# A change to a kernel

A Trainium2 kernel in raw Bass. Each change is traced through the code before it is run; then its result is given, and at the end why.

## The inputs

The reference program's inputs, by name, type and shape:

~~~text
L0_attn_x: float32 [2, 1024, 128]
L0_attn_W_Q: float32 [128, 128]
L0_attn_W_KV: float32 [128, 256]
L0_attn_W1: float32 [128, 128]
L0_attn_b1: float32 [128]
L0_attn_W2: float32 [128, 128]
L0_attn_b2: float32 [128]
L0_ffn_n1_w: float32 [128]
L0_ffn_n2_w: float32 [128]
L0_ffn_wq: float32 [128, 128]
L0_ffn_wk: float32 [128, 128]
L0_ffn_wv: float32 [128, 128]
L0_ffn_wo: float32 [128, 128]
L0_ffn_qn_w: float32 [8]
L0_ffn_kn_w: float32 [8]
L0_ffn_gate_w: float32 [4, 128]
L0_ffn_e0_up: float32 [256, 128]
L0_ffn_e0_down: float32 [128, 256]
L0_ffn_e1_w1: float32 [256, 128]
L0_ffn_e1_w2: float32 [256, 128]
L0_ffn_e1_down: float32 [128, 256]
L0_ffn_e2_l1: float32 [256, 128]
L0_ffn_e2_l2: float32 [256, 256]
L0_ffn_e2_l3: float32 [256, 256]
L0_ffn_e2_l4: float32 [128, 256]
L0_ffn_e3_down: float32 [128, 128]
L0_ffn_e3_up: float32 [256, 128]
L0_ffn_e3_out: float32 [128, 256]
L1_attn_W_K: float32 [16, 64, 128]
L1_attn_W_Q: float32 [16, 64, 128]
L1_attn_W_V: float32 [16, 64, 128]
L1_attn_W_O: float32 [128, 1024]
L1_ffn_Wg: float32 [128, 8]
L1_ffn_W11: float32 [8, 128, 256]
L1_ffn_W12: float32 [8, 128, 256]
L1_ffn_W2: float32 [8, 256, 128]
~~~

## The kernel

This version passes the check below. Parts that the changes do not touch are left out, as marked.

~~~python
from contextlib import ExitStack
import numpy as np
import concourse.bass as bass
from concourse import mybir
F32 = mybir.dt.float32
F32R = mybir.dt.float32r
I32 = mybir.dt.int32
U32 = mybir.dt.uint32
ALU = mybir.AluOpType
ACT = mybir.ActivationFunctionType
AX = mybir.AxisListType
P = 128
B, S, D = 2, 1024, 128
NT = B * S // P
TB = S // P
NC = B * S // 512
LN_EPS = 1e-5
RMS_EPS = 1.1920929e-07
MASKED = -1e30
LR = 1e-3
CS = 64
CHUNKS = S // CS
SWEEPS = 5
CONVERGED = 2.0 ** -11
H0, HD0 = 16, 8
HG = 4
QM = 24
M_ZERO = 32
# ... lines 29 to 31 left out
SLOTS = TILES1 * P
assert TILES1 * P >= 2 * B * S + E1 * (P - 1)
W0_PARTS = [("wq_ttt", 128), ("wk_ttt", 128), ("wv_ttt", 128), ("w1", 128), ("w2", 128), ("w2t", 128),
            ("b1_rows", 128), ("b2_rows", 128), ("b1_col", 1), ("b2_col", 1), ("n1", 1), ("n2", 1),
            ("qn", 8), ("kn", 8), ("wqkv", 384), ("wo", 128), ("gate", 4),
            ("e0_up", 256), ("e0_down", 256), ("e1_w1", 256), ("e1_w2", 256), ("e1_down", 256),
            ("e2_l1", 256), ("e2_l2", 512), ("e2_l3", 512), ("e2_l4", 256),
            ("e3_down", 128), ("e3_up", 256), ("e3_out", 256)]
W1_PARTS = [("wq", H1 * HD1), ("wk", H1 * HD1), ("wv", H1 * HD1), ("wo", H1 * HD1), ("gate", E1),
            ("w11", E1 * HID), ("w12", E1 * HID), ("w2", E1 * HID)]
def offsets(parts):
    at, out = 0, {}
    for name, n in parts:
        out[name] = (at, at + n)
        at += n
    return out, at
# ... lines 48 to 50 left out
    def __init__(self, sem, names):
        self.sem, self.names = sem, list(names)
        self.per_trip = len(self.names)
        self.index = {n: i + 1 for i, n in enumerate(self.names)}
    def at(self, name, trip, back=0):
        return trip * self.per_trip + (self.index[name] + self.per_trip * (1 - back))
def program(nc, x_in, w0_in, w1_in, out):
    with ExitStack() as ctx:
        def sb(name, shape, dt=F32):
            return ctx.enter_context(nc.sbuf_tensor(name, shape, dt))
        def sem(name):
            return ctx.enter_context(nc.semaphore(name))
        PS = ctx.enter_context(nc.psum_tensor("PS", [P, 8, 512], F32))
        by_expert = nc.dram_tensor("by_expert", (SLOTS, D), F32).ap()
        expert_out = nc.dram_tensor("expert_out", (SLOTS, D), F32).ap()
        X = sb("X", [P, NT, D])
        XT = sb("XT", [P, B * S + CS])
# ... lines 68 to 81 left out
        HI = pe_[:, :, :, :].rearrange("p h m n -> p (h m n)").rearrange("p (t n) -> p t n", t=NT)
        ZT = pe_[:, 2:4, :, :]
        QZ, SZ = (pe_[:, 2 * a:2 * a + 2, :, :].rearrange("p h m n -> p (h m) n") for a in range(2))
# ... lines 85 to 99 left out
        with nc.sbuf_tensor("qta", [P, HG, S], F32R) as qta, nc.sbuf_tensor("qtb", [P, HG, S], F32R) as qtb:
# ... lines 101 to 104 left out
        with ExitStack() as early:
            def sb0(name, shape, dt=F32):
                return early.enter_context(nc.sbuf_tensor(name, shape, dt))
# ... lines 108 to 122 left out
            STN = 3 * P + 2 * P + 2
# ... lines 124 to 134 left out
            XN = sb0("XN", [P, NT, D])
# ... lines 136 to 140 left out
        def area(n):
            taken[0] += n
            assert taken[0] <= 14336, taken
            return arena[:, taken[0] - n:taken[0]]
        QKV = area(NT * 3 * D).rearrange("p (t n) -> p t n", t=NT)
        LO = area(NT * 2 * D).rearrange("p (t n) -> p t n", t=NT)
# ... lines 147 to 154 left out
        def head_parts(name):
            return sb(name, [P, B * 2 * S], F32R).rearrange("p (b h n) -> p b h n", b=B, h=2)
        QA, KA, KB = (head_parts(n) for n in ("QA", "KA", "KB"))
        RAW = sb("RAW", [P, 2, S])
        VS = sb("VS", [P, B, TB, P])
        WOZ = sb("WOZ", [P, H1, D])
        NPROB = 3
        PN = sb("PN", [P, NPROB, S])
        PTB = sb("PTB", [P, 8 * 512])
        Z1 = sb("Z1", [P, 2, 512])
        mask_row = sb("mask_row", [P, S])
        NM = sb("NM", [P, 2 * TB])
        SM = sb("SM", [P, 2, 2 * TB])
        RS = sb("RS", [P, 2 * TB])
        XM = sb("XM", [P, NT, D])
        HB = sb("HB", [P, 4, 2 * P])
        YS = sb("YS", [P, 4 * D])
        lower = lr_mask
        sel = lr_mask_h[:, :].rearrange("p (t e) -> p t e", e=8)
        offs = wqkv_n[:, 256:256 + TILES1].bitcast(I32)
        idx = wqkv_n[:, 296:296 + 2 * NT].bitcast(U32).rearrange("p (t k) -> p t k", k=2)
        w_two = wqkv_n[:, 328:328 + 2 * NT].rearrange("p (t k) -> p t k", k=2)
        scr = ots[:, :, :].rearrange("p a n -> p (a n)")
        XGT, TH = scr[:, 0:512], scr[:, 512:1024].rearrange("p (j n) -> p j n", j=2)
        GV = wqkv_n[:, 0:2 * P]
        lo_ = W1_AT["wo"][0]
        XGS = W1[:, lo_:lo_ + 1024].rearrange("p (m c n) -> p m c n", m=2, c=4)
        lo_ = W1_AT["w11"][0]
        WST = W1[:, lo_:lo_ + 8 * 3 * HID].rearrange("p (j n) -> p j n", j=8)
        YG = [XM, W1[:, lo_:lo_ + NT * D].rearrange("p (t d) -> p t d", t=NT)]
        def w0(name, lo=0, hi=None):
            a, b = W0_AT[name]
            return W0[:, a + lo:(b if hi is None else a + hi)]
        def w1(name, lo=0, hi=None):
            a, b = W1_AT[name]
            return W1[:, a + lo:(b if hi is None else a + hi)]
# ... lines 191 to 194 left out
        N_CONST = 1
# ... lines 196 to 209 left out
            def pe(self, chunk, name, sweep=None):
                if name in self.pe0:
                    return chunk * self.tm + (2 + self.pe0.index(name))
                if name in self.pes:
                    return chunk * self.tm + sweep * len(self.pes) + (2 + len(self.pe0) + self.pes.index(name))
                return (chunk + 1) * self.tm + 1
            def dv(self, chunk, name, sweep=None):
                if name in self.dv0:
                    return chunk * self.td + (2 + self.dv0.index(name))
                if name in self.dvs:
                    return chunk * self.td + sweep * len(self.dvs) + (2 + len(self.dv0) + self.dvs.index(name))
                return chunk * self.td + (2 + len(self.dv0) + self.sweeps * len(self.dvs) + self.dv1.index(name))
            def dv_before(self, chunk, sweep):
                return chunk * self.td + sweep * len(self.dvs) + (1 + len(self.dv0))
            def ac(self, chunk, sweep=None):
                return chunk * self.ta + (2 if sweep is None else sweep + 3)
# ... lines 226 to 229 left out
        SWEEP_B = [(c, j) for c in range(2) for j in range(4 * c + 4)]
        NB = len(SWEEP_B)
        LAST = [3, NB - 1]
        TRIPS = B * H0 // HG
# ... lines 234 to 238 left out
        TURN_BANK = 7
        def turned(kind, half):
            return [(kind, half)] + [("copy", kind, half, h) for h in range(HG)]
# ... lines 242 to 258 left out
        def train(q):
            steps = [("t", q, "base")]
            for k in range(SWEEPS):
                steps += [("t", q, "zc", k)]
                steps += [("t", q, "kvn")] if k + 1 == SWEEPS else []
                steps += [("t", q, "y", k), ("t", q, "ds", k), ("t", q, "dc", k)]
            return steps + [("t", q, "up")]
        def merge(turns, **streams):
            left = {name: list(items) for name, items in streams.items()}
            order = [left[name].pop(0) for name in turns]
            assert not any(left.values())
            return order
        SLOT = merge(("stsftssfffffsstttffstfssfstsffftffffsftftfsstssftfsstftssftfstfftsfsttfsstsfstffffftfffts"
                 "ftftsssftfsssfstfstfstsffststfsstfstfssftsffstsfstfftsffsstssfsftfssfsstffttfstfffttfstfs"), t=train(1) + train(0), f=FIRST0, s=SECOND0)
        SLOT_HEAD = merge(("fttftffffffftfffffffftfffftffftfftffftffffffffffffftfftfftfftffftfftfftfftffttfftfftfftfff"
                 "fft"), t=train(0), f=FIRST0)
        SLOT_TAIL = merge(("ssttssstsstsssstssssstssssstsstsststsssststststssstssssstststsssstssssstssssstssststs"), t=train(1), s=SECOND0)
        for half, last in ((0, ("st", 3, HG - 1)), (1, ("st", NB - 1, HG - 1))):
            assert SLOT.index(("tq2", half)) > SLOT.index(last)
        def is_turn(r):
            return r[0] in ("tk", "tq", "tq2", "to")
# ... lines 280 to 303 left out
        UPDATE = ["w1", "b1", "b1c", "w2", "b2", "b2c"]
        tpe, tact, tdve = [], [], []
        for q in range(2):
            tpe += [(q, "base")]
            tdve += [(q, n) for n in ("zbt", "zb", "vbt", "vb")]
            for k in range(SWEEPS):
# ... lines 310 to 313 left out
                tdve += ([(q, "z", k)] if k else []) + [(q, n, k) for n in ("st", "sm")]
                tdve += [] if k else [(q, "cd"), (q, "cm")]
                tdve += [(q, n, k) for n in ("dyt", "u", "dym", "d", "g3", "dz")] + [(q, "g1") if last else (q, "g2", k)]
                tdve += [] if k else [(q, "cc"), (q, "co")]
# ... lines 318 to 323 left out
        def unit(name, blocks, rhs, then, dst):
            units.append((name, blocks, rhs, then, dst))
        HU = {}
        def slot(name):
            HU.setdefault(name, len(HU))
            return HU[name]
        def layer(tag, wname, k_blocks, m_blocks, src, then):
            for m in range(m_blocks):
                blocks = [w0(wname, kb * 128 * m_blocks + m * 128, kb * 128 * m_blocks + m * 128 + 128)
                          for kb in range(k_blocks)]
                rhs = [None] * k_blocks if src is None else [slot((src, kb)) for kb in range(k_blocks)]
                unit((tag, m), blocks, rhs, then, slot((tag, m)) if then != "none" else None)
# ... lines 336 to 353 left out
        DOWN = {0: ("e0_down", "e0h"), 1: ("e1_down", "e1v"), 2: ("e2_l4", "e2c"), 3: ("e3_out", "e3b")}
# ... lines 355 to 358 left out
        for kind, u in seq0:
# ... lines 360 to 366 left out
        def unit_freed(u):
            then = units[u][3]
            return (m0_act, ("u", u)) if then == "gelu" else (m0_dve, ("sg", u) if then == "silu" else ("tm", u))
        def two(name):
            return sem(name + "_0"), sem(name + "_1")
        ROUNDS = B * H1 // 2
        TURNS = [(u, k) for u in range(2 * TB) for k in range((u // 2 + 4) // 4)]
        GROUPS = [range(0, 4), range(4, 6), range(6, 8)]
        GROUP_OF = {i: g for g, tiles_ in enumerate(GROUPS) for i in tiles_}
        PAIRS = range(0, TB, 2)
        S_BANK = [u % 4 if u < 8 else 2 * (u % 2) for u in range(2 * TB)]
        S_AFTER = {0: (14,), 1: (14,), 2: (15,), 3: (15,), 8: (4, 5), 9: (6, 7)}
        S_AFTER.update({u: (u - 4,) for u in range(4, 8)})
        S_AFTER.update({u: (u - 2,) for u in range(10, 16)})
        Z_BANK = 6
        RING = (4, 5, 7)
        def steps1(text):
            steps = []
            for word in text.split():
                name = word.rstrip("'+")
                kind = name.rstrip("0123456789.")
                late = word.count("'") - word.count("+")
                steps.append(((kind,) + tuple(int(n) for n in name[len(kind):].split(".")), late))
            return steps
        PE1 = steps1("S0 T14.1' md0' S1 q1+ T13.1' S2 mt0 S3 T15.0' k0+ T14.0' q0+ S4 T15.1' mu1 T1.0 S5 T0.0 pv2' "
                     "T2.0 S6 T3.0 mu0 S7 k1+ gate0+ T5.0 S8 T4.0 T6.0 v1+ S9 mu2 S10 w6' T7.0 w4' S11 T8.0 T8.1 pv0 "
                     "T9.1 T9.0 T10.1 S12 gate1 T10.0 mu3 T11.0 S13 v0+ w0 w2 T11.1 S14 T13.0 S15 T12.1 T12.0 pv1")
        DVE1 = steps1("mx13' x0' tc11.1' x2' mx14' mx15' cm0' ql1 zc1' cm1' mx0 mx1 qr1+ kd1 mx2 gate1 kr0+ mx3 tc15.1' "
                     "cm2' mh1 mx5 tc0.0 mx4 tc1.0 ql0+ zc2' cm3' cm4' cm5' mx6 mh0 mx7 mx8 tc6.0 kd0+ gate0+ mx9 mh2 "
                     "x6' cm7' mx10 x4' cm6' mx11 tc9.1 tc9.0 mx12 gate2 mh3")
        ACT1 = steps1("ex14' tc12.1' tc14.1' ex15' my0' tc13.1' mc0 tc15.0' ex0 gate0 tc14.0' ex1 qr0+ mg1 ex2 ex3 ex4 "
                     "ex5 tc3.0 tc2.0 mg0 ex6 kr1+ tc5.0 ex7 tc4.0 ex8 vc1+ mg2 ex9 tc7.0 tc8.1 tc8.0 ex10 ex11 tc10.1 "
                     "zc0 tc10.0 mg3 tc11.0 ex12 vc0+ ex13 tc13.0 tc12.0")
        POOL1 = steps1("kh1' qh1' kh0 qh0 kl0 kl1' send0")
        MOE_FROM, BATCHES = 4, TILES1 // 4
        ROUTER_STEPS = 2
        MOE = ("mt", "mc", "mu", "mg", "mh", "md", "my")
        ONCE = {"send": range(MOE_FROM - B, MOE_FROM), "cm": (ROUNDS - 1,)}
        def rounds(steps):
            for slot in range(-1, ROUNDS + 1):
                for item, late in steps:
                    r = slot - late
                    if item[0] == "gate":
                        if r == 0:
                            yield item, r
                    elif item[0] in ONCE:
                        if r in ONCE[item[0]]:
                            yield item, r
                    elif item[0] in MOE:
                        if 0 <= r - MOE_FROM < BATCHES:
                            yield item, r
                    elif 0 <= r < ROUNDS:
                        yield item, r
        scored, turned, weighed, added, staged1 = (
            sem("l1_scores"), sem("l1_turned"), sem("l1_pv"), sem("l1_out_products"), sem("l1_qkv_products"))
        score_max, low_q, dup_k, out_added = (
            sem("l1_max"), sem("l1_q_low"), sem("l1_k_doubled"), sem("l1_out_added"))
        score_exp = sem("l1_exp")
        turned_a, turned_v, z_a, z_v, raw_a, raw_v, val_a, val_v = (
            sem("l1_turned_by_act"), sem("l1_turned_by_dve"), sem("l1_z_by_act"), sem("l1_z_by_dve"),
            sem("l1_raw_by_act"), sem("l1_raw_by_dve"), sem("l1_v_by_act"), sem("l1_v_by_dve"))
        high_q, high_k, low_k = sem("l1_q_high"), sem("l1_k_high"), sem("l1_k_low")
        gl_taken, prefix_made, prefix_taken = (
            sem("l1_gate_logits_taken"), sem("l1_prefix_made"), sem("l1_prefix_taken"))
        chosen, routed = sem("l1_experts_chosen"), sem("l1_tokens_placed")
        tok_turned, up_made, down_made = sem("m1_tokens_turned"), sem("m1_up"), sem("m1_down")
        gate_tanh, hid_made = sem("m1_gate_tanh"), sem("m1_hidden")
        tok_a, tok_v, out_a, out_v = (
            sem("m1_tokens_by_act"), sem("m1_tokens_by_dve"), sem("m1_out_by_act"), sem("m1_out_by_dve"))
        slots_cleared, y_stored, half_combined = (
            sem("m1_slots_cleared"), sem("m1_out_stored"), sem("m1_half_combined"))
        combined = two("m1_combined")
        weights_in, tokens_in = two("m1_weights_in"), two("m1_tokens_in")
        dispatched = [sem(f"m1_dispatched_{k}") for k in range(2)]
        fetched = [sem(f"m1_fetched_{k}") for k in range(2)]
        done1 = {}
        def counts(steps, **signals):
            n = {}
            for item, r in rounds(steps):
                if item[0] == "gate" or item[0] in ONCE:
                    continue
                s = signals[item[0]]
                if item[0] == "mh":
                    n[s.name] = n.get(s.name, 0) + 1
                    done1[("mh", item[1], "g"), r] = (s, n[s.name])
                if item[0] == "x":
                    for part in ("r", 0, 1, 2):
                        n[s.name] = n.get(s.name, 0) + 1
                        done1[("x", item[1], part), r] = (s, n[s.name])
                n[s.name] = n.get(s.name, 0) + 1
                done1[item, r] = (s, n[s.name])
        counts(PE1, S=scored, T=turned, pv=weighed, w=added, q=staged1, k=staged1, v=staged1,
               mt=tok_turned, mu=up_made, md=down_made)
        counts(DVE1, mx=score_max, ql=low_q, kd=dup_k, x=out_added, tc=turned_v, zc=z_v, qr=raw_v, kr=raw_v, vc=val_v,
               mh=hid_made, mc=tok_v, my=out_v)
        counts(ACT1, ex=score_exp, tc=turned_a, zc=z_a, qr=raw_a, kr=raw_a, vc=val_a,
               mg=gate_tanh, mc=tok_a, my=out_a)
        counts(POOL1, qh=high_q, kh=high_k, kl=low_k)
        done1[("gl", 0), 0] = (gl_taken, 1)
        done1[("gl", 1), 0] = (prefix_taken, 1)
        ring_bank, ring_before, in_ring = {}, {}, []
        for item, r in rounds(PE1):
            if item[0] in ("T", "w", "q", "k", "v", "gate", "mt", "mu", "md"):
                ring_bank[item, r] = RING[len(in_ring) % len(RING)]
                ring_before[item, r] = in_ring[-len(RING)] if len(in_ring) >= len(RING) else None
                taker = {"T": "tc", "w": "x", "q": "qr", "k": "kr", "v": "vc", "gate": "gl", "mt": "mc", "mu": "mh", "md": "my"}[item[0]]
                in_ring.append(((taker,) + item[1:], r))
        def after(e, item, r):
            if r >= (MOE_FROM if item[0] in MOE else 0):
                s, n = done1[item, r]
                e.wait_ge(s, n)
        def after_ring(e, item, r):
            if ring_before[item, r] is not None:
                after(e, *ring_before[item, r])
        def after_all(e, items, r):
            last = {}
            for item in items:
                s, n = done1[item, r]
                last[s.name] = max(last.get(s.name, (0, s))[0], n), s
            for n, s in last.values():
                e.wait_ge(s, n)
        pe_all = pe_[:, :, :, :].rearrange("p h m n -> p (h m n)")
        def half_of(g, r):
            return (ROUNDS_PER * r + g) % 2
        ROUNDS_PER = len(GROUPS)
        def probs(g, r):
            n = 512 if g == 0 else 256
            return (pe_all, PTB[:, :])[half_of(g, r)].rearrange("p (h j n) -> p h j n", h=2, n=n)
        def columns(i):
            return slice((i - GROUPS[GROUP_OF[i]][0]) * P, (i - GROUPS[GROUP_OF[i]][0] + 1) * P)
        def prob_rows(u, r):
            return PN[:, (2 * TB * r + u) % NPROB, 0:(u // 2 + 1) * P]
        def scores_of(u):
            w = (u // 2 + 1) * P
            banks = PS[:, S_BANK[u]:S_BANK[u] + (w + 511) // 512, :]
            return banks.rearrange("p a n -> p (a n)")[:, 0:w]
        def turned_to(u, k, r):
            i, h = u // 2, u % 2
            n = min(4, i + 1 - 4 * k)
            return (probs(GROUP_OF[i], r)[:, h, 4 * k:4 * k + n, columns(i)],
                    PS[:, ring_bank[("T", u, k), r], 0:n * P].rearrange("p (j n) -> p j n", j=n))
        def z_to(g, r):
            n = len(GROUPS[g]) * P
            return Z1[:, half_of(g, r), 0:n], PS[:, Z_BANK, 0:n]
        def raw_to(kind, c, r):
            return RAW[:, ("q", "k").index(kind), 512 * c:512 * (c + 1)], PS[:, ring_bank[(kind, c), r], :]
        def values_to(c, r):
            return (VS[:, r % 2, 4 * c:4 * c + 4, :],
                    PS[:, ring_bank[("v", c), r], :].rearrange("p (t n) -> p t n", t=4))
        def tokens_to(r):
            return XGT, PS[:, ring_bank[("mt", 0), r], :]
        def out_to(r):
            return YS[:, :], PS[:, ring_bank[("md", 0), r], :]
        def batch(r):
            return r - MOE_FROM
        def head_rows(h):
            return slice(h * HD1, (h + 1) * HD1)
# ... lines 524 to 542 left out
        def parity(sweep):
            return (sweep + SWEEPS) % 2
        def chunk_before(q):
            return (0, 0) if q else (1, 1)
        def of_batch(b):
            return slice(b * TB, (b + 1) * TB)
        def head_half(v, b):
            return v[:, b * TB * 32:(b + 1) * TB * 32]
        def head_factors(b):
            def heads_of(lo, hi):
                return QKV[:, of_batch(b), lo:hi].rearrange("p t (h e) -> p t h e", e=HD0)
            inverse = head_half(hss, b).rearrange("p (t h) -> p t h", t=TB).unsqueeze(3).broadcast_to([P, TB, 32, HD0])
            weights = [w0(n).unsqueeze(1).unsqueeze(1).broadcast_to([P, TB, H0, HD0]) for n in ("qn", "kn")]
            return [(heads_of(0, 2 * D), inverse), (heads_of(0, D), weights[0]), (heads_of(D, 2 * D), weights[1])]
        def wait(e, steps, name, trip, back=0):
            e.wait_ge(steps.sem, steps.at(name, trip, back))
        def tiles(ap, t, n=1):
            return ap[:, bass.ds(t, n), :]
        block = ctx.enter_context(nc.Block())
        @block.sync
        def _(sp):
# ... lines 564 to 568 left out
            sp.wait_ge(s0_pe.sem, s0_pe.at(("to", 1), TRIPS - 1))
            for lo, hi in ((0, W1_AT["wv"][1]), W1_AT["gate"]):
                sp.dma_start(W1[:, lo:hi], w1_in[:, lo:hi]).then_inc(w1_loaded, 16)
            sp.wait_ge(wo_zero, 1)
            for lo in range(0, TILES1, H1):
                n = min(H1, TILES1 - lo)
                sp.dma_start(by_expert[lo * P:(lo + n) * P, :].rearrange("(j p) d -> p j d", p=P), WOZ[:, 0:n, :])\
                    .then_inc(slots_cleared, 16)
            sp.wait_ge(slots_cleared, 48)
# ... lines 578 to 586 left out
            for n in range(BATCHES):
                r = MOE_FROM + n
                after(sp, ("md", 0), r - 2)
                for j in range(4):
                    at = sp.value_load(offs[0:1, 4 * n + j:4 * n + j + 1], min_val=0, max_val=(E1 - 1) * HID)
                    sp.dma_start(WST[:, 4 * (n % 2) + j, :].rearrange("p (a n) -> p a n", a=3),
                                 experts_in[:, :, bass.ds(at, HID)]).then_inc(weights_in[n % 2], 16)
                if n == 0:
                    for k in range(2):
                        sp.wait_ge(dispatched[k], 16 * NT)
                after(sp, ("mt", 0), r - 2)
                sp.dma_start(XGS[:, n % 2, :, :], by_expert[4 * n * P:4 * (n + 1) * P, :].rearrange("(c p) d -> p c d", p=P))\
                    .then_inc(tokens_in[n % 2], 16)
                if n:
                    after(sp, ("my", 0), r - 1)
                    sp.dma_start(expert_out[4 * (n - 1) * P:4 * n * P, :].rearrange("(c p) d -> p c d", p=P),
                                 YS[:, :].rearrange("p (c d) -> p c d", c=4)).then_inc(y_stored, 16)
            after(sp, ("my", 0), MOE_FROM + BATCHES - 1)
            sp.dma_start(expert_out[4 * (BATCHES - 1) * P:SLOTS, :].rearrange("(c p) d -> p c d", p=P),
                         YS[:, :].rearrange("p (c d) -> p c d", c=4)).then_inc(y_stored, 16)
            for b in range(B):
# ... lines 608 to 611 left out
        def _(pool):
            count = [0]
            def link(ins):
                count[0] += 1
                ins.then_inc(pool_chain, 1)
                pool.wait_ge(pool_chain, count[0])
# ... lines 618 to 644 left out
            def ttt(run):
                with pool.Fori(0, CHUNKS) as c:
                    pool.wait_ge(run.mm, c * run.tm + 1)
                    src = XT[:, 0:B * S].rearrange("p (b s) -> p b s", b=B)[:, :, bass.ts(c, CS)]
                    pool.tensor_copy(xc[:, :, :], src).then_inc(run.staged, 1)
            pool.wait_ge(xt_done[0], NC)
# ... lines 651 to 655 left out
            def heads(ap, b, g, off):
                v = ap[:, b * TB:(b + 1) * TB, bass.ds(g * (HG * HD0) + off, HG * HD0)]
                return v.rearrange("p t (h e) -> p t h e", h=HG)
            def put(tm, at):
                return tm.rearrange("p t (h n) -> p t h n", h=HG)[:, :, :, at:at + HD0]
            def tokens(q, pair):
                p, back = chunk_before(q)
                wait(pool, t_pe, (p, "kvn"), pair, back)
                at = pair * (2 * CS) + (q + 1) * CS
                for e in range(B):
                    ins = pool.tensor_copy(xc[:, e, :], XT[:, bass.ds(at + e * S, CS)])
                ins.then_inc(t_pool.sem, 1)
            def keys(trip, b, g):
                wait(pool, f0_pe, ("tk", 1), trip, 1)
                pool.tensor_copy(put(tmk, 0), heads(QKV, b, g, D))
                pool.tensor_copy(put(tmk, HD0), heads(LO, b, g, D))
                pool.tensor_copy(put(tmk, 2 * HD0), heads(QKV, b, g, D)).then_inc(s0_keys, 1)
            def queries(b, g):
                tmq = tmqs[:, b, :, :]
                pool.tensor_copy(put(tmq, 0), heads(QKV, b, g, 0))
                pool.tensor_copy(put(tmq, HD0), heads(QKV, b, g, 0))
                pool.tensor_copy(put(tmq, 2 * HD0), heads(LO, b, g, 0))
                pool.memset(tmq.rearrange("p t (h n) -> p t h n", h=HG)[:, :, :, QM:QM + 1], 0.0)\
                    .then_inc(s0_queries, 1)
            def values(trip, b, g):
                wait(pool, s0_pe, ("pv", NB - 1), trip, 1)
                pool.tensor_copy(put(tmv, 0), heads(QKV, b, g, 2 * D)).then_inc(s0_values, 1)
            def diagonals(trip, some):
                for n in some:
                    wait(pool, s0_act, ("ex", n, HG - 1), trip)
                    block = pe_[:, :, n % 2, 0:P]
                    pool.affine_select(out=block, in_=block, compare_op=ALU.is_ge, fill=0.0, base=0,
                                       pattern=[[0, HG], [1, P]], channel_multiplier=-1).then_inc(s0_masked, 1)
            def slot(s, before, b, g, more):
                values(before, b, g)
                tokens(1, before)
                diagonals(before, DIAG0[0:4])
                if more:
                    keys(s + 1, b, g + 1)
                    wait(pool, f0_pe, ("tq2", 1), before)
                    queries(b, g + 1)
                tokens(0, s)
                diagonals(before, DIAG0[4:8])
# ... lines 699 to 712 left out
            for i in range(TRIPS // 2 - 1):
                slot(i * 2 + 1, i * 2, 0, i, True)
                slot(i * 2 + 2, i * 2 + 1, 1, i, True)
            slot(TRIPS - 1, TRIPS - 2, 0, TRIPS // 2 - 1, False)
            values(TRIPS - 1, 1, TRIPS // 2 - 1)
            tokens(1, TRIPS - 1)
            diagonals(TRIPS - 1, DIAG0)
            pool.wait_ge(ttt_flag, 1)
            settled = pool.value_load(flag_i[0:1, 0:1], min_val=0, max_val=1)
            with pool.If(settled == 0):
                ttt(ttt_full)
            with pool.Else():
                pool.nop()
            pool.wait_ge(m0_pe.sem, m0_pe.at(seq0[-1], NC - 1))
            pool.wait_ge(m0_dve.sem, m0_dve.at(dve0[-1], NC - 1))
            pool.wait_ge(xt_ps[1], NC)
            link(pool.memset(mask_row[:, :], 0.0))
            last = mask_row[:, S - P:S]
            link(pool.affine_select(out=last, in_=last, compare_op=ALU.is_ge, fill=MASKED, base=0,
                                    pattern=[[-1, P]], channel_multiplier=1))
            link(pool.memset(lower[:, :], 1.0))
            link(pool.affine_select(out=lower[:, :], in_=lower[:, :], compare_op=ALU.is_ge, fill=0.0, base=-1,
                                    pattern=[[1, P]], channel_multiplier=-1))
            for h in range(2):
                link(pool.memset(KB[head_rows(1 - h), :, h, :].bitcast(F32), 0.0))
            def send(b):
                pool.wait_ge(routed, 1)
                pool.wait_ge(slots_cleared, 48)
                for t in range(TB * b, TB * (b + 1)):
                    for k in range(2):
                        if t:
                            pool.wait_ge(dispatched[k], 16 * t)
                        pool.indirect_dma_start(
                            by_expert[:, :], bass.IndirectOffsetOnAxis(idx[:, t, k:k + 1], 0), XM[:, t, :], None,
                            bounds_check=SLOTS - 1, oob_is_err=False).then_inc(dispatched[k], 16)
                for k in range(2):
                    pool.wait_ge(dispatched[k], 16 * TB * (b + 1))
            for item, r in rounds(POOL1):
                kind = item[0]
                if kind == "send":
                    after(pool, *last)
                    send(r - ONCE[kind][0])
                    continue
                last = item, r
                c, b = item[1], r % 2
                cols = slice(512 * c, 512 * (c + 1))
                if kind == "qh":
                    after(pool, ("qr", c), r)
                    after(pool, ("S", 15), r - 2)
                    for h in range(2):
                        ins = pool.tensor_copy(QA[head_rows(h), b, h, cols], RAW[head_rows(h), 0, cols])
                    ins.then_inc(high_q, 1)
                elif kind == "kh":
                    after(pool, ("kr", c), r)
                    after(pool, ("S", 15), r - 2)
                    for h in range(2):
                        ins = pool.tensor_copy(KA[head_rows(h), b, h, cols], RAW[head_rows(h), 1, cols])
                    ins.then_inc(high_k, 1)
                elif kind == "kl":
                    after(pool, ("kh", c), r)
                    for h in range(2):
                        rows = head_rows(h)
                        ins = pool.tensor_tensor(KB[rows, b, h, cols], RAW[rows, 1, cols],
                                                 KA[rows, b, h, cols].bitcast(F32), ALU.subtract)
                    ins.then_inc(low_k, 1)
                if (item, r) == (("kl", 1), 0):
                    after(pool, ("kl", 1), 0)
                    pool.memset(WOZ[:, :, :], 0.0).then_inc(wo_zero, 1)
                    pool.wait_ge(wo_zero, 1)
            after(pool, *last)
            pool.wait_ge(y_stored, 16 * BATCHES)
            for t in range(NT):
                for k in range(2):
                    if t:
                        pool.wait_ge(fetched[k], 16 * t)
                    pool.indirect_dma_start(YG[t // TB][:, 2 * (t % TB) + k, :], None, expert_out[:, :],
                                            bass.IndirectOffsetOnAxis(idx[:, t, k:k + 1], 0),
                                            bounds_check=SLOTS - 1, oob_is_err=False).then_inc(fetched[k], 16)
        @block.scalar
        def _(act):
            act.sem_inc(f0_act.sem, f0_act.per_trip)
            act.sem_inc(s0_act.sem, s0_act.per_trip)
            act.sem_inc(m0_act.sem, m0_act.per_trip)
            act.sem_inc(t_act.sem, t_act.per_trip)
            act.sem_inc(ttt_full.th, 1)
            act.wait_ge(const_ready, N_CONST)
            def norm(layer):
                act.wait_ge(ln_var[layer], NT)
                act.activation(sd[:, :], mv[:, :, 1], ACT.Sqrt, bias=eps[:, 0:1]).then_inc(ln_sd[layer], 1)
                for c in range(NC):
                    act.wait_ge(xt_ps[layer], c + 1)
                    act.copy(XT[:, c * 512:(c + 1) * 512], PS[:, c, :]).then_inc(xt_done[layer], 1)
            norm(0)
            act.wait_ge(rms_ss[0], NT)
            act.activation(rms_sd[:, :], ssq[:, :], ACT.Sqrt, bias=eps[:, 1:2], scale=1.0 / D)\
                .then_inc(rms_sq[0], 1)
            act.wait_ge(ln_done[0], NT + 1)
            def evict(ts):
                for t in ts:
                    act.wait_ge(qkv_ps, t + 1)
                    act.activation(QKV[:, t, :], PS[:, 4 + t % 4, 0:3 * D], ACT.Copy, scale=rms_r[:, t:t + 1])\
                        .then_inc(qkv_done, 1)
            def square(b):
                act.wait_ge(qkv_done, TB * (b + 1))
                act.activation(LO[:, of_batch(b), :], QKV[:, of_batch(b), 0:2 * D], ACT.Square).then_inc(hsq, 1)
            def root(b):
                act.wait_ge(hsum, b + 1)
                act.activation(head_half(hsd, b), head_half(hss, b), ACT.Sqrt, bias=eps[:, 1:2], scale=1.0 / HD0)\
                    .then_inc(hroot, 1)
# ... lines 822 to 830 left out
            def ttt(run):
                with act.Fori(0, CHUNKS) as c:
                    act.wait_ge(run.mm, run.pe(c, "kv"))
                    act.copy(kv[:, :, :], PS[:, 0, :].rearrange("p (a n) -> p a n", a=4)).then_inc(run.th, 1)
                    with act.Fori(0, run.trips) as trip:
                        for par in range(2):
                            sweep = trip * 2 + par
                            act.wait_ge(run.ew, run.dv(c, "z", sweep))
                            act.activation(th[:, :, :], zh[:, :, :], ACT.Tanh).then_inc(run.th, 1)
# ... lines 840 to 895 left out
            for c in range(NC):
                act.wait_ge(xf_ps, c + 1)
                act.activation(XT[:, c * 512:(c + 1) * 512], PS[:, c, :], ACT.Copy, scale=w0("n2"))\
                    .then_inc(xf_cp, 1)
            def gate(layer, experts):
                act.wait_ge(gl_sub[layer], 1)
                act.activation(ge[:, :, 0:experts], lg[:, :, 0:experts], ACT.Exp).then_inc(gl_exp[layer], 1)
            gate(0, E0)
            with act.Fori(0, NC) as c:
                for u, (name, _, _, then, dst) in enumerate(units):
# ... lines 906 to 914 left out
            for item, r in rounds(ACT1):
# ... lines 916 to 946 left out
                elif kind == "vc":
# ... lines 948 to 951 left out
                    act.activation(dst, src, ACT.Copy).then_inc(val_a, 1)
                elif kind == "gate":
                    gate(1, E1)
                elif kind == "mc":
                    after(act, ("mt", 0), r)
# ... lines 957 to 973 left out
        def _(dve):
            count = [0]
            def link(ins):
                count[0] += 1
                ins.then_inc(dve_chain, 1)
                dve.wait_ge(dve_chain, count[0])
# ... lines 980 to 983 left out
            def norm(layer):
# ... lines 985 to 992 left out
                link(dve.reciprocal(rstd[:, :], sd[:, :]))
                to = XM if layer else XN
                for t in range(NT):
                    dve.tensor_scalar(to[:, t, :], X[:, t, :], mv[:, t, 0:1], rstd[:, t:t + 1], ALU.subtract,
                                      ALU.mult).then_inc(ln_done[layer], 1)
                dve.wait_ge(ln_done[layer], NT)
            def rms(which):
                squares = LO[:, :, 0:D]
                for t in range(NT):
                    dve.tensor_tensor_reduce(squares[:, t, :], XN[:, t, :], XN[:, t, :], 1.0, 0.0, ALU.mult, ALU.add,
                                             ssq[:, t:t + 1]).then_inc(rms_ss[which], 1)
# ... lines 1004 to 1016 left out
            def head_sums(b):
                dve.wait_ge(hsq, b + 1)
                dve.tensor_reduce(head_half(hss, b).rearrange("p (t h) -> p t h", t=TB),
                                  LO[:, of_batch(b), :].rearrange("p t (h e) -> p t h e", e=HD0), AX.X, ALU.add)\
                    .then_inc(hsum, 1)
# ... lines 1022 to 1093 left out
            def train_step(trip, q, name, k=None):
                def on(dep, *a):
                    wait(dve, t_dve, (q, dep) + a, trip)
                def done(ins):
                    ins.then_inc(t_dve.sem, 1)
# ... lines 1099 to 1124 left out
                elif name == "y":
                    wait(dve, t_pe, (q, "yt", k), trip)
                    if k == 0:
                        on("cm")
                    done(dve.scalar_tensor_tensor(gd[:, 0, :], PS[:, 1, 0:P], 1.0 / D, vb[:, 0, :], ALU.mult,
                                                  ALU.subtract))
# ... lines 1131 to 1140 left out
                elif name == "dc":
# ... lines 1142 to 1152 left out
                    if k == 0:
                        on("cm")
                        done(check_bounds())
                        on("cc")
                        done(check_keep())
                elif name == "up":
                    for dst, bank, lo, hi, by in ((ST_W1, 0, 0, P, -LR), (ST_B1, 0, P, 2 * P, -LR / 2),
# ... lines 1160 to 1164 left out
                        done(dve.scalar_tensor_tensor(dst, PS[:, bank, lo:hi], by, dst, ALU.mult, ALU.add))
            def check_difference(last=False):
                ins = dve.tensor_tensor(grc[:, 6:8, :], gr[:, 1, 1:3, :], gr[:, 0, 1:3, :], ALU.subtract)
                if last:
                    return ins
                ins.then_inc(t_dve.sem, 1)
            def check_maxima():
                return dve.tensor_reduce(cmax[:, :], grc[:, 4:8, :], AX.X, ALU.max, apply_absolute_value=True)
            def check_bounds():
                return dve.scalar_tensor_tensor(cin[:, :], cmax[:, 0:2], CONVERGED, cmax[:, 2:4], ALU.mult, ALU.is_ge)
            def check_keep():
                return dve.tensor_tensor(okay[:, :], okay[:, :], cin[:, :], ALU.min)
            def next_g1():
                return dve.scalar_tensor_tensor(g1[:, :], PS[:, 1, 2 * P:3 * P], 1.0, lr_mask_h[:, :], ALU.add,
                                                ALU.mult)
# ... lines 1180 to 1183 left out
            def slot(order, s, before, b, g):
                kta_, tmq = kta[:, b, :], tmqs[:, b, :, :]
                for r in order:
# ... lines 1187 to 1214 left out
                    elif r[0] == "to":
# ... lines 1216 to 1219 left out
                        wait(dve, s0_dve, ("rc", c), before)
                        dst = Z0[:, (1 - b) * TB + 4 * c:(1 - b) * TB + 4 * c + 4, bass.ds(g * (HG * HD0), HG * HD0)]
                        dve.tensor_tensor(dst.rearrange("p t (h e) -> p t h e", h=HG),
                                          ov[:, :, 0:HD0].rearrange("p (i h) n -> p i h n", i=4),
# ... lines 1224 to 1274 left out
            dve.tensor_tensor(X[:, :, :], X[:, :, :], XN[:, :, :], ALU.add).then_inc(x_plus, 1)
            def gate(layer, experts, wts):
                n = experts
                l, e_, p_ = lg[:, :, 0:n], ge[:, :, 0:n], gp[:, :, 0:n]
                dve.wait_ge(gl_ps[layer], 1)
                bank = ring_bank[("gate", 0), 0] if layer else 6
                ps = PS[:, bank, 0:NT * n].rearrange("p (t e) -> p t e", e=n)
                if layer == 0:
# ... lines 1283 to 1292 left out
                def rows(v):
                    return v.unsqueeze(2).broadcast_to([P, NT, n])
# ... lines 1295 to 1309 left out
                    def other(k):
                        return p_[:, :, f:f + 1].broadcast_to([P, NT, k])
# ... lines 1312 to 1340 left out
            def placement():
# ... lines 1342 to 1355 left out
                dve.wait_ge(prefix_made, 1)
                bank = ring_bank[("gate", 1), 0]
                link(dve.tensor_copy(pos, PS[:, bank, 0:NT * E1].rearrange("p (t e) -> p t e", e=E1)))
                link(dve.tensor_copy(run[:, 0, 8:8 + NT, :], PS[:, bank, NT * E1:2 * NT * E1]
# ... lines 1360 to 1389 left out
                yield
                link(dve.tensor_scalar(idx[:, :, :].rearrange("p t k -> p k t"), two_of[:, 0:2, :], 1.0, float(SLOTS - 1),
                                       ALU.subtract, ALU.min))
                yield
# ... lines 1394 to 1409 left out
                dve.sem_inc(routed, 1)
            for _ in gate(0, E0, wt0):
                pass
            dve.wait_ge(x_plus, 1)
            with dve.Fori(0, NC) as c:
                for kind, u in seq0:
                    if kind == "dn":
                        bank = 6 + dn_order.index(u) % 2
                        wait(dve, m0_pe, ("dn", u), c)
                        for i in range(4):
                            if u != dn_order[0]:
                                wait(dve, m0_dve, ("ac", dn_order[dn_order.index(u) - 1], i), c)
                            xs = X[:, bass.ds(c * 4 + i, 1), M_ZERO:D]
                            dve.scalar_tensor_tensor(
                                xs, PS[:, bank, i * P:i * P + D - M_ZERO].unsqueeze(1),
                                wt0[:, u, bass.ds(c * 4 + i, 1)], xs, ALU.mult, ALU.add).then_inc(m0_dve.sem, 1)
                        continue
                    then = units[u][3]
# ... lines 1428 to 1438 left out
            norm(1)
            router, held = gate(1, E1, wt1), True
            halves = [0]
            for item, r in rounds(DVE1):
                kind = item[0]
                if kind == "gate":
                    held = False
                elif kind == "cm":
                    for t in (2 * item[1], 2 * item[1] + 1):
                        after(dve, ("x", t % TB // 2 * 2), ROUNDS - 2 + t // TB)
                        for k in range(2):
                            dve.wait_ge(fetched[k], 16 * (t + 1))
# ... lines 1451 to 1542 left out
        def _(pe):
# ... lines 1544 to 1547 left out
            def turn(layer, src, ready, done, first_bank=0):
                for t in range(NT):
                    if ready is not None:
                        pe.wait_ge(ready, t + 1)
                    ins = pe.transpose(PS[:, first_bank + t // 4, (t % 4) * P:(t % 4 + 1) * P], src[:, t, :],
                                       ident[:, :])
                    if t % 4 == 3:
                        ins.then_inc(done, 1)
# ... lines 1556 to 1563 left out
            def mm(*args, **kw):
                return pe.matmul(*args, skip_group_check=True, **kw)
            def ttt(run):
                def ps(bank, k):
                    return PS[:, bank, k * P:(k + 1) * P]
                xcv = xc[:, :, :].rearrange("p b s -> p (b s)")
                with pe.Fori(0, CHUNKS) as c:
# ... lines 1571 to 1581 left out
                    with pe.Fori(0, run.trips) as trip:
                        for par in range(2):
# ... lines 1584 to 1592 left out
                            mm(ps(1, 0), ST_W2, s_t, start=True, stop=False)
                            mm(ps(1, 1), s_t, ST_W2, start=False, stop=False).then_inc(run.mm, 1)
                            pe.wait_ge(run.ew, run.dv(c, "g2", sweep))
                            mm(ps(1, 0), dyo, g2[:, :], start=False, stop=False)
                            mm(ps(1, 1), g2[:, :], dyo, start=False, stop=True).then_inc(run.mm, 1)
                            pe.wait_ge(run.ew, run.dv(c, "dy", sweep))
                            mm(ps(0, 3), dyt, dyt, start=True, stop=True)
                            mm(ps(1, 2), dyt, ST_W2T, start=True, stop=False).then_inc(run.mm, 1)
                            pe.wait_ge(run.ew, run.dv(c, "g3", sweep))
                            mm(ps(1, 2), g3[:, :], s_tm, start=False, stop=True).then_inc(run.mm, 1)
                    pe.wait_ge(run.ew, run.dv_before(c, run.sweeps))
                    dy, dz, s_tm = gr[:, 1, 1, :], gr[:, 1, 2, :], sl[:, 1, :]
# ... lines 1605 to 1611 left out
            def train_step(trip, q, name, k=None):
                def ps(bank, i):
                    return PS[:, bank, i * P:(i + 1) * P]
                def on(dep, *a):
                    wait(pe, t_dve, (q, dep) + a, trip)
# ... lines 1617 to 1651 left out
                elif name == "dc":
                    on("g3", k)
                    mm(ps(0, 3), g3[:, :], s_tm, start=False, stop=True).then_inc(t_pe.sem, 1)
                    if k + 1 < SWEEPS:
                        mm(ps(1, 2), s_t, s_t, start=True, stop=True).then_inc(t_pe.sem, 1)
# ... lines 1657 to 1670 left out
            def keys_values():
                xcv = xc[:, :, :].rearrange("p b s -> p (b s)")
                wk, wv = w0("wk_ttt"), w0("wv_ttt")
                mm(PS[:, 1, 0:P], wk, xcv, start=True, stop=True)
                mm(PS[:, 1, P:2 * P], xcv, wk, start=True, stop=True)
                mm(PS[:, 1, 2 * P:3 * P], wv, xcv, start=True, stop=True)
                return mm(PS[:, 1, 3 * P:4 * P], xcv, wv, start=True, stop=True)
# ... lines 1678 to 1807 left out
            pe.wait_ge(xf_cp, NC)
            def gate(layer, weights, experts, bank):
                for t in range(NT):
                    ins = pe.matmul(PS[:, bank, t * experts:(t + 1) * experts], XT[:, t * P:(t + 1) * P], weights,
                                    start=True, stop=True)
                ins.then_inc(gl_ps[layer], 1)
# ... lines 1814 to 1970 left out
def pack(parts, made):
    cols = []
    for name, n in parts:
        a = np.asarray(made[name], np.float32).reshape(P, n)
        cols.append(a)
    return np.ascontiguousarray(np.concatenate(cols, axis=1))
def blocks_of(wt):
    k, n = wt.shape
    return wt.reshape(k // P, P, n).transpose(1, 0, 2).reshape(P, -1)
# ... lines 1980 to 2002 left out
def kernel(**inputs):
    from concourse import bacc
    from concourse.bass_utils import run_bass_kernel_spmd
    x, w0, w1 = layout(inputs)
    nc = bacc.Bacc("TRN2", target_bir_lowering=False, num_devices=1)
    args = [nc.dram_tensor(n, a.shape, F32, kind="ExternalInput").ap()
            for n, a in (("x", x), ("w0", w0), ("w1", w1))]
    out = nc.dram_tensor("out", (B * S, D), F32, kind="ExternalOutput").ap()
    program(nc, *args, out)
    r = run_bass_kernel_spmd(nc, [{"x": x, "w0": w0, "w1": w1}], core_ids=[0])
    return r.results[0]["out"].reshape(B, S, D)
~~~

## The check

Each version is built for the chip and then run in the instruction-level simulator with its race detector on. The run must end, and the outputs must be finite and agree with the reference within bounds. A version can fail by a data race, a semaphore race, a deadlock, NaN or inf, wrong values, a read of memory that it has not written, or a refusal by the build. The simulator fills memory that was never written with NaN and refuses most reads of bytes that still belong to an earlier tile.

## Change 1, to the kernel above

~~~diff
--- before.py
+++ after.py
@@ -397,11 +397,12 @@
         ACT1 = steps1("ex14' tc12.1' tc14.1' ex15' my0' tc13.1' mc0 tc15.0' ex0 gate0 tc14.0' ex1 qr0+ mg1 ex2 ex3 ex4 "
                      "ex5 tc3.0 tc2.0 mg0 ex6 kr1+ tc5.0 ex7 tc4.0 ex8 vc1+ mg2 ex9 tc7.0 tc8.1 tc8.0 ex10 ex11 tc10.1 "
                      "zc0 tc10.0 mg3 tc11.0 ex12 vc0+ ex13 tc13.0 tc12.0")
-        POOL1 = steps1("kh1' qh1' kh0 qh0 kl0 kl1' send0")
+        POOL1 = steps1("kh1' qh1' send1 kh0 qh0 kl0 kl1' send0")
         MOE_FROM, BATCHES = 4, TILES1 // 4
         ROUTER_STEPS = 2
         MOE = ("mt", "mc", "mu", "mg", "mh", "md", "my")
-        ONCE = {"send": range(MOE_FROM - B, MOE_FROM), "cm": (ROUNDS - 1,)}
+        SENDS = {(("send", 0), 2): range(0, 12), (("send", 1), 3): range(12, 16),
+                 (("send", 0), 3): range(16, 28), (("send", 1), 4): range(28, 32)}
         def rounds(steps):
             for slot in range(-1, ROUNDS + 1):
                 for item, late in steps:
@@ -409,8 +410,11 @@
                     if item[0] == "gate":
                         if r == 0:
                             yield item, r
-                    elif item[0] in ONCE:
-                        if r in ONCE[item[0]]:
+                    elif item[0] == "send":
+                        if (item, r) in SENDS:
+                            yield item, r
+                    elif item[0] == "cm":
+                        if r == ROUNDS - 1:
                             yield item, r
                     elif item[0] in MOE:
                         if 0 <= r - MOE_FROM < BATCHES:
@@ -443,7 +447,7 @@
         def counts(steps, **signals):
             n = {}
             for item, r in rounds(steps):
-                if item[0] == "gate" or item[0] in ONCE:
+                if item[0] in ("gate", "send", "cm"):
                     continue
                 s = signals[item[0]]
                 if item[0] == "mh":
@@ -735,23 +739,21 @@
                                     pattern=[[1, P]], channel_multiplier=-1))
             for h in range(2):
                 link(pool.memset(KB[head_rows(1 - h), :, h, :].bitcast(F32), 0.0))
-            def send(b):
+            def send(some):
                 pool.wait_ge(routed, 1)
                 pool.wait_ge(slots_cleared, 48)
-                for t in range(TB * b, TB * (b + 1)):
-                    for k in range(2):
-                        if t:
-                            pool.wait_ge(dispatched[k], 16 * t)
-                        pool.indirect_dma_start(
-                            by_expert[:, :], bass.IndirectOffsetOnAxis(idx[:, t, k:k + 1], 0), XM[:, t, :], None,
-                            bounds_check=SLOTS - 1, oob_is_err=False).then_inc(dispatched[k], 16)
-                for k in range(2):
-                    pool.wait_ge(dispatched[k], 16 * TB * (b + 1))
+                for n in some:
+                    t, k = n // 2, n % 2
+                    if t:
+                        pool.wait_ge(dispatched[k], 16 * t)
+                    pool.indirect_dma_start(
+                        by_expert[:, :], bass.IndirectOffsetOnAxis(idx[:, t, k:k + 1], 0), XM[:, t, :], None,
+                        bounds_check=SLOTS - 1, oob_is_err=False).then_inc(dispatched[k], 16)
             for item, r in rounds(POOL1):
                 kind = item[0]
                 if kind == "send":
                     after(pool, *last)
-                    send(r - ONCE[kind][0])
+                    send(SENDS[item, r])
                     continue
                 last = item, r
                 c, b = item[1], r % 2
@@ -781,6 +783,8 @@
                     pool.wait_ge(wo_zero, 1)
             after(pool, *last)
             pool.wait_ge(y_stored, 16 * BATCHES)
+            for k in range(2):
+                pool.wait_ge(dispatched[k], 16 * NT)
             for t in range(NT):
                 for k in range(2):
                     if t:
~~~

### Trace

1. The hunks, in order.
- POOL1 gains a word `send1` after `qh1'`.
- `ONCE` becomes `SENDS`, a table from (item, round) to a range of flat numbers n.
- `rounds` gets separate branches for "send" and "cm".
- `counts` skips "gate", "send" and "cm" by name.
- `send(some)` takes n with `t, k = n // 2, n % 2`, and loses the two waits at its end. It touches `dispatched[0..1]`, `idx`, `XM` and `by_expert`.
- The call becomes `send(SENDS[item, r])`.
- Before the fetch loop, two waits on `dispatched[k]` for `16 * NT` are added.

2. Sizes. NT = 2·1024/128 = 16. `offs` occupies 256 to 256+TILES1 and `idx` begins at 296. `SLOTS` must cover 4096 + 127·E1, and with E1 = 8 that is 5112, so 40 tiles fit. BATCHES is then 10. Three clears (`slots_cleared` 48) of at most H1 tiles each are consistent with H1 = 16, giving ROUNDS = 16. The definitions are left out, but nothing below depends on these beyond ROUNDS exceeding 4.

3. Does parsing give the keys that `SENDS` uses? For `send1`, `rstrip("0123456789.")` gives "send", the tuple is ("send", 1), and late is 0. So r equals slot.
Slot 2: kh1(1), qh1(1), send1 with r=2 (not in the table), kh0(2), qh0(2), kl0(2), kl1(1), then send0 r=2 with n 0..11.
Slot 3: kh1(2), qh1(2), send1 r=3 with n 12..15, kh0(3), qh0(3), kl0(3), kl1(2), send0 r=3 with n 16..27.
Slot 4: kh1(3), qh1(3), send1 r=4 with n 28..31, kh0(4), and so on; send0 r=4 is not in the table.
All 32 numbers appear once, in increasing order. `SENDS[item, r]` finds each key, since `rounds` yields only keys in the table.

4. Is "cm" altered? Before, it was yielded when r was in `(ROUNDS - 1,)`; now when r == ROUNDS - 1. That is the same set. `counts` skips the same kinds as before, so the numbers in `done1` do not move. No printed use of `ONCE` survives. Lines 1451 to 1542 are left out, and nothing printed points to a use there.

5. Is `last` valid at each send? At send0(2) it is (("kl",1),1). At send1(3) it is (("qh",1),2). At send0(3) it is (("kl",1),2). At send1(4) it is (("qh",1),3). Each is in `done1` through `counts(POOL1, qh=high_q, kh=high_k, kl=low_k)`. The scatter reads `XM` and `idx` and writes `by_expert`, while kh writes KA from RAW. No bytes are shared.

6. Semaphore values. t=0: both scatters are issued without a wait. t=1: k=0 waits `dispatched[0]` ≥ 16, k=1 waits `dispatched[1]` ≥ 16.
At the first cut, n=11 is t=5, k=1, and both semaphores rise towards 96. n=12 is t=6, k=0 and waits `dispatched[0]` ≥ 96; n=13 waits `dispatched[1]` ≥ 96.
At the middle cut, n=16 is t=8 and waits 128. At the last, n=28 is t=14 and waits 224; n=31 is t=15 and brings `dispatched[1]` to 256.
Can two DMAs fill one semaphore at once? The Trainium skill's DMA page warns that two in flight on one semaphore make intermediate counts ambiguous. Here scatter t for k is issued only after 16·t has arrived on its own semaphore, so at most one is in flight per semaphore. The lost waits at 128 and 256 inside `send` are replaced by the next scatter's wait at 128 and by the added wait at 256. Each threshold is met by one set of increments only.

7. Does any consumer lose its order with the last scatters? Removed: the Pool's waits at 128 and 256 when a send ended.
The reader of `by_expert` is SP, which at n == 0 has `sp.wait_ge(dispatched[k], 16 * NT)` for both k before its first load into XGS. It does not rely on the Pool having waited.
The zero writes to `by_expert` are ordered before by `pool.wait_ge(slots_cleared, 48)`, still at the head of every send.

8. What overwrites the sources of a scatter in flight? `YG[0]` is `XM`, and the fetches for t 0..7 write its 16 rows. The pair to check is a scatter's read of `XM` against a fetch's write. The added `pool.wait_ge(dispatched[k], 16 * NT)` stands between `y_stored` and the fetch loop and covers both semaphores; earlier scatters are covered by the chain in step 6. `idx` (296 to 328) does not overlap `GV` (0 to 256), `offs` or `w_two` (from 328). The fetches only read `idx`.

9. Do Pool instructions now running beside a scatter collide with it? After n=11 come kh1(2) and qh1(2); after n=15 kh0(3), qh0(3), kl0(3), kl1(2); after n=27 kh1(3) and qh1(3); after n=31 kh0(4) and its followers. They read RAW and write QA, KA and KB, which are their own SBUF tensors. No access overlaps `XM`, `idx` or `by_expert`.
Two scatters with different k in flight together name different slots through `idx`; placement's lines are partly left out. That pair was already concurrent within each t. At a cut, k=0 of the new t may overlap k=1 of the old t, as it also could inside the earlier loop.

10. Deadlock. The first send stays at the end of slot 2, so what must precede `routed` is unchanged. The last part, n 28..31, now follows kh1(3) and qh1(3). Those wait for kr1 and qr1 of round 3 and S15 of round 1. `kr1+` and `qr1+` place those evictions in slot 2, fed by `k1+` and `q1+` of slot 2 on TensorE.
SP's 256 gates tokens_in for batch 0, needed by mt0 of round 4 in TensorE slot 4 after S2(4). Does n 28..31 depend on anything at or after that point? Apart from kh1(3) and qh1(3), its predecessors are work of slots up to 3. No cycle arises. send1(3) likewise sits behind kh1(2) and qh1(2), needing S15 of round 0 and slot-1 evictions.

11. Can the final waits stall? `y_stored` at 16·BATCHES requires SP's batches, which already required both semaphores at 256. The added waits are met on arrival, and nothing clears the semaphores in printed lines.

12. Weighing. No fault was found. The riskiest new access is a fetch into `XM` after sends that no longer wait for themselves; the added waits at 256 cover it. The loss of the end waits is also covered for SP by its own waits. The remaining doubt is the left-out users of these names. The forecast is that the version passes.

Verdict before the run: it passes the check (chance of passing: 90 in 100).

### Result

The version failed with a data race.

~~~text
RaceCondition: Serialization hazard (Pool instruction with Q7 core 4 reading SBUF partitions 64-79 then Pool instruction with Q7 core 0 reading SBUF partitions 64-79): the earlier instruction completes at semaphore $178 >= 96 and engine Pool has only waited for $178 >= 80 when the current instruction issues; two Q7 cores both reading, or both writing, the same 16 SBUF partitions at the same time can corrupt data and hang the Pool engine (seen on trn2 hardware). Make the Pool engine wait for the earlier instruction's completion before it issues the current one.
Earlier instruction:
I-1153 :  PL DMACopy out=[dt.float32@by_expert_set:[[128, 5120], [1, 128]]] in=[dt.float32@XM_set+640:[[2048, 128], [1, 128]], dt.uint32@wqkv_n_set+306:[[384, 128], [1, 1]], R[Pool_val_5119_1151]] queue=qPoolDynamic mode=Copy oob_is_err=False cce_op=AluOpType.bypass single_packet=False ant_dge_precooked=False  update:S[m1_dispatched_0]+=16
Current instruction:
I-1161 :  PL TensorCopy out=[dt.float32r@KA_set+263680:[[4096, 64], [1, 512]]] in=[dt.float32@RAW_set+132608:[[2048, 64], [1, 512]]]  update:S[l1_k_high]++1
~~~

## Trying a fix

The earlier instruction reads `XM_set+640` and `wqkv_n_set+306`: 640 = 5·128 and 306 = 296 + 10, so it is scatter n = 10 (t 5, k 0). It completes at `m1_dispatched_0` 96, while 80 was its own issue wait. The current one writes `KA_set+263680` = 64·4096 + 1536: partition 64, buffer 0, h 1, c 1, the kh1 copy of round 2. A compute copy counts its cores from partition 64, so core 0 reads partitions 64-79, which core 4 reads for the scatter. Dropping the waits that ended `send` set this off; step 9 compared only tensors. All four parts have this gap, on both semaphores. The repair must wait for both before the Pool leaves `send`; one place there covers every following compute instruction.

~~~diff
--- before.py
+++ after.py
@@ -750,4 +750,6 @@
                         by_expert[:, :], bass.IndirectOffsetOnAxis(idx[:, t, k:k + 1], 0), XM[:, t, :], None,
                         bounds_check=SLOTS - 1, oob_is_err=False).then_inc(dispatched[k], 16)
+                for k in range(2):
+                    pool.wait_ge(dispatched[k], 16 * (t + 1))
             for item, r in rounds(POOL1):
                 kind = item[0]
~~~

The parts end at n = 11, 15, 27 and 31, so the waits ask for 96, 128, 224 and 256 on both semaphores, exactly what the scatters issued so far supply. No scatter is then in flight when a copy on `head_rows(1)` starts. The four-part split stays. The scatters waited for are already issued and need no later Pool work, so no cycle arises. The remaining risk is a fault of the new send positions that this message hid; the trace's order argument makes that small. Chance of passing: 90 in 100.

The patched version passed the check.

The run confirms that waiting on both semaphores at the end of `send` removes the race, and that no deadlock follows; the patched version was not run on a chip. The patch cures the fault and keeps the four parts. It gives up the overlap of each part's last scatters with the copies that follow, `h = 0` copies included. The added waits for `16 * NT` before the fetches are now already met. Neither the later cuts nor the second semaphore was tested alone.

## Why change 1 failed

The deciding rule comes from the message: two Q7 cores must not both read, or both write, the same 16 SBUF partitions at once, even where no bytes are shared. The Trainium skill's GPSIMD page gives the groundwork: consecutive Pool instructions are no barrier between cores. Before the change, the waits for `16 * TB * (b + 1)` protected these lines. The message reports corruption and hangs on trn2 hardware, so a chip could be harmed too.

The trace in hindsight. Step 9 went wrong. It listed kh1(2) after n = 11, and closed with "No access overlaps `XM`, `idx` or `by_expert`". It assumed that only shared bytes matter, and never compared the start partitions of `head_rows(1)` and the scatter's operands.

Step 6 counted correctly, but its claim that the lost waits "are replaced" is false for this hazard: a later wait does not replace one at the end of the part. At the first cut, kh1(2) and qh1(2) are issued before the wait at 96. At the second, kh0(3) and its followers come before the wait at 128, and after n = 31 copies come before the added wait at 256. Step 7 looked only for consumers of the data. Step 12 named the fetch into `XM` as the riskiest new access; the riskiest were the copies on `head_rows(1)` that now follow each part.

Step 5 used the same byte argument for copies ahead of a scatter. What holds there is `after(pool, *last)` with the per-core FIFO of the Trainium skill's TensorE page: a core that has finished the last item has finished those before it. The patched version leaves that order as it was, and passed.

To carry over. When a wait between a Pool-issued indirect DMA and later Pool compute is removed or moved, compare the start partitions of their operands: different starts can put two Q7 cores on the same 16 partitions. Where both would read, or both would write, those partitions, the earlier instruction's completion must be waited for even if no bytes are shared.
